# A change to a kernel

A Trainium2 kernel in Tile. Each change is traced through the code before it is run; then its result is given, and at the end why.

## The inputs

From the reference program:

~~~python
kernel_name = 'mk_adj_resnorm_d4_adj_512_a15b75'
~~~

The reference program's inputs, by name, type and shape:

~~~text
x: float32 [128, 128, 512]
adj: float32 [128, 128]
L0_gnn_b: float32 [128]
L1_gnn_Wq: float32 [512, 512]
L1_gnn_bq: float32 [512]
L1_gnn_Wk: float32 [512, 512]
L1_gnn_bk: float32 [512]
L1_gnn_Wv: float32 [512, 512]
L1_gnn_bv: float32 [512]
L1_gnn_Wo: float32 [512, 512]
L1_gnn_bo: float32 [512]
L2_gnn_W: float32 [512, 512]
L2_gnn_a: float32 [1024, 1]
L2_gnn_beta: float32 [1]
L3_gnn_weight: float32 [512, 512]
L3_gnn_bias: float32 [512]
~~~

## The kernel

This version passes the check below.

~~~python
from contextlib import ExitStack
import concourse.bass as bass
import concourse.tile as tile
from concourse import mybir
from concourse.masks import make_identity
from concourse._compat import with_exitstack
F32 = mybir.dt.float32
AF = mybir.ActivationFunctionType
ALU = mybir.AluOpType
AX = mybir.AxisListType
P = 128
S = 32
Q = P // S
EPS = 1e-5
TINY = 1.1754944e-38
STRIDE = 26.010
PLACE = {
    "LD": -51.04, "ST0": -21.84, "A": 0.00, "R": 3.27, "P0": 4.29, "AP0": 6.24, "MX1": 7.17,
    "MX2": 11.19, "TX": 18.91, "QK0": 47.48, "QE0": 49.33, "QK1": 50.16, "QE1": 52.47,
    "QK2": 58.50, "QE2": 60.35, "QK3": 67.17, "QE3": 69.02, "V": 94.91, "SC": 98.41,
    "VE": 98.53, "M": 99.62, "SM1": 100.87, "SMS": 102.08, "EXP": 103.43, "SM2": 105.41,
    "SMN": 109.08, "MS1": 110.43, "MS2": 113.43, "TS": 121.70, "O": 134.56, "OE": 135.70,
    "C1": 136.41, "Y": 141.76, "Y1": 145.32, "P1": 146.97, "AP1": 148.29, "L": 149.66,
    "E": 155.93, "E1": 156.18, "EE": 157.55, "E2": 158.85, "BT": 160.42, "BE": 160.69,
    "GT": 161.59, "GE": 163.11, "U": 164.27, "U1": 167.89, "UE": 168.70, "U2": 169.45,
    "UP": 170.26, "U3": 172.86, "P2": 174.18, "AP2": 175.50, "NX": 179.26, "NE": 180.33,
    "C3": 180.33, "Z": 182.93, "Z1": 188.34, "P3": 190.02, "AP3": 191.34, "OUT": 195.06,
}
@with_exitstack
def kernel_body(
    ctx: ExitStack,
    tc: tile.TileContext,
    x: bass.AP,
    adj: bass.AP,
    b0: bass.AP,
    wq: bass.AP,
    bq: bass.AP,
    wk: bass.AP,
    bk: bass.AP,
    wv: bass.AP,
    bv: bass.AP,
    wo: bass.AP,
    bo: bass.AP,
    w2: bass.AP,
    a2: bass.AP,
    beta: bass.AP,
    w3: bass.AP,
    b3: bass.AP,
    out: bass.AP,
):
    nc = tc.nc
    B, N, D = x.shape
    H = 8
    HD = D // H
    C = D // P
    assert N == P and D == 512 and B % 2 == 0
    QK_SCALE = 1.0 / HD**0.5
    ALPHA = 0.2
    const = ctx.enter_context(tc.tile_pool(name="const", bufs=1))
    work = ctx.enter_context(tc.tile_pool(name="work", bufs=2))
    small = ctx.enter_context(tc.tile_pool(name="small", bufs=4))
    dram = ctx.enter_context(
        tc.tile_pool(name="dram", bufs=2, space=bass.MemoryType.DRAM)
    )
    psum = ctx.enter_context(
        tc.tile_pool(name="psum", bufs=2, space=bass.MemoryType.PSUM)
    )
    def mm_tile(name):
        return psum.tile([P, 512], F32, tag="mm", name=name, bufs=4)
    def tr_tile(name):
        return psum.tile([P, C, P], F32, tag="tr", name=name, bufs=2)
    def tiny(name, n, size=1):
        return small.tile([P, size], F32, tag=name, name=f"{name}_{n}")
    adj_sb = const.tile([P, P], F32, tag="adj", name="adj_sb")
    nc.sync.dma_start(out=adj_sb, in_=adj)
    b0_sb = const.tile([P, 1], F32, tag="b0", name="b0_sb")
    nc.scalar.dma_start(out=b0_sb, in_=b0.rearrange("(p o) -> p o", o=1))
    xg = {}
    def load(b):
        xg[b] = work.tile([P, D], F32, tag="xg", name=f"xg_{b}", bufs=4)
        nc.sync.dma_start(out=xg[b], in_=x[b])
    load(0)
    load(1)
    def weight(w, name):
        t = const.tile([P, C, D], F32, tag=name, name=name)
        nc.sync.dma_start(out=t, in_=w.rearrange("(c p) f -> p c f", p=P))
        return t
    def turned_weight(w, name):
        t = const.tile([P, C, D], F32, tag=name, name=name)
        v = w.rearrange("(q c s) f -> q s c f", q=Q, s=S)
        for q in range(Q):
            nc.sync.dma_start(out=t[q * S : (q + 1) * S], in_=v[q])
        return t
    def column(v, name):
        t = const.tile([P, C], F32, tag=name, name=name)
        nc.scalar.dma_start(out=t, in_=v.rearrange("(c p) -> p c", p=P))
        return t
    def row(v, offset, size, name, pool=const, tag=None):
        t = pool.tile([P, size], F32, tag=tag or name, name=name)
        nc.scalar.dma_start(
            out=t,
            in_=bass.AP(
                tensor=v.tensor, offset=v.offset + offset, ap=[[0, P], [1, size]]
            ),
        )
        return t
    wq_sb = turned_weight(wq, "wq_sb")
    wk_sb = turned_weight(wk, "wk_sb")
    wv_sb = turned_weight(wv, "wv_sb")
    wo_sb = weight(wo, "wo_sb")
    w2_sb = weight(w2, "w2_sb")
    w3_sb = weight(w3, "w3_sb")
    bq_sb = column(bq, "bq_sb")
    bk_sb = column(bk, "bk_sb")
    bv_sb = column(bv, "bv_sb")
    bo_bc = row(bo, 0, D, "bo_bc")
    a_bc = [row(a2, i * D, D, f"a{i}_bc", work, "junk") for i in range(2)]
    beta_c = row(beta, 0, 1, "beta_c")
    b3_bc = row(b3, 0, D, "b3_bc")
    ident = const.tile([P, P], F32, tag="ident", name="ident")
    make_identity(nc, ident)
    neg_half = const.tile([P, 1], F32, tag="neg_half", name="neg_half")
    nc.gpsimd.memset(neg_half, -0.5)
    beta_id = const.tile([P, P], F32, tag="beta_id", name="beta_id")
    def transposed(src, name):
        ps = tr_tile(f"ps_{name}")
        nc.tensor.transpose(ps[:, 0, :], src, ident)
        t = const.tile([P, P], F32, tag=name, name=name)
        nc.vector.tensor_copy(t, ps[:, 0, :])
        return t
    adjT = transposed(adj_sb, "adjT")
    mask = const.tile([P, P], F32, tag="mask", name="mask")
    naT = const.tile([P, P], F32, tag="naT", name="naT")
    wa_bc = [
        const.tile([P, D], F32, tag=f"wa{i}", name=f"wa{i}_bc") for i in range(2)
    ]
    def prepare_mask():
        nc.vector.tensor_scalar(mask, adj_sb, -1.0, 1.0, op0=ALU.mult, op1=ALU.add)
        nc.vector.tensor_scalar(mask, mask, -1e9, None, op0=ALU.mult)
    def prepare_norm():
        deg = tiny("deg", 0)
        nc.vector.tensor_reduce(deg, adj_sb, AX.X, ALU.add)
        pos = tiny("pos", 0)
        nc.vector.tensor_scalar(pos, deg, 0.0, None, op0=ALU.is_gt)
        dis = tiny("dis", 0)
        nc.vector.tensor_scalar(dis, deg, TINY, None, op0=ALU.max)
        nc.gpsimd.tensor_tensor(dis, dis, neg_half, ALU.pow)
        nc.vector.tensor_tensor(dis, dis, pos, ALU.mult)
        na = work.tile([P, P], F32, tag="e", name="na_rows")
        nc.vector.tensor_scalar(na, adj_sb, dis, None, op0=ALU.mult)
        ps = tr_tile("ps_naT")
        nc.tensor.transpose(ps[:, 0, :], na, ident)
        nc.vector.tensor_scalar(naT, ps[:, 0, :], dis, None, op0=ALU.mult)
    def prepare_row():
        ps = mm_tile("ps_bo")
        for k in range(C):
            nc.tensor.matmul(
                ps,
                lhsT=bv_sb[:, k : k + 1].to_broadcast([P, P]),
                rhs=wo_sb[:, k, :],
                start=(k == 0),
                stop=(k == C - 1),
            )
        nc.vector.tensor_tensor(bo_bc, ps, bo_bc, ALU.add)
    def prepare_logits():
        nc.vector.tensor_scalar(beta_id, ident, beta_c, None, op0=ALU.mult)
        for i in range(2):
            col = tiny(f"wa_col{i}", 0, C)
            for c in range(C):
                prod = work.tile([P, D], F32, tag="m", name=f"prod_{i}_{c}")
                nc.vector.scalar_tensor_tensor(
                    prod,
                    w2_sb[:, c, :],
                    1.0,
                    a_bc[i],
                    op0=ALU.mult,
                    op1=ALU.mult,
                    accum_out=col[:, c : c + 1],
                )
            ps = tr_tile(f"ps_wa{i}")
            for c in range(C):
                nc.tensor.transpose(
                    ps[:, c, :], col[:, c : c + 1].to_broadcast([P, P]), ident
                )
            nc.vector.tensor_copy(wa_bc[i], ps.rearrange("p c f -> p (c f)"))
    mean_var, scale_shift = {}, {}
    r0, x1, dx, xT, qT, kT, pqk = {}, {}, {}, {}, {}, {}, {}
    scores, probs, sums, dp, sT, v, oT = {}, {}, {}, {}, {}, {}, {}
    x2, s12, e, bT, gT, pu, m, x3, nx, o = ({} for _ in range(10))
    def stats(t, key):
        st = tiny("st", key, 6)
        nc.vector.bn_stats(st, t)
        mean_var[key] = tiny("mv", key, 2)
        nc.vector.bn_aggr(mean_var[key], st)
    def norm(key, shift=None):
        mv = mean_var.pop(key)
        rstd = tiny("rstd", key)
        nc.gpsimd.tensor_scalar(rstd, mv[:, 1:2], EPS, None, op0=ALU.add)
        nc.gpsimd.tensor_tensor(rstd, rstd, neg_half, ALU.pow)
        mean = mv[:, 0:1]
        if shift is not None:
            mean = tiny("mean", key)
            nc.gpsimd.tensor_scalar(
                mean, mv[:, 0:1], shift, shift, op0=ALU.add, op1=ALU.subtract
            )
        off = tiny("off", key)
        nc.gpsimd.tensor_scalar(off, mean, rstd, -1.0, op0=ALU.mult, op1=ALU.mult)
        scale_shift[key] = rstd, off
    def apply(dst, src, key):
        rstd, off = scale_shift.pop(key)
        nc.scalar.activation(dst, src, AF.Identity, bias=off, scale=rstd)
    def product(ps, lhs, w):
        for k in range(C):
            nc.tensor.matmul(
                ps, lhsT=lhs(k), rhs=w[:, k, :], start=(k == 0), stop=(k == C - 1)
            )
    def ST0(b):
        stats(xg[b], f"l0_{b}")
    def A(b):
        r0[b] = mm_tile(f"ps_a_{b}")
        nc.tensor.matmul(r0[b], lhsT=adjT, rhs=xg[b], start=True, stop=True)
    def R(b):
        ps = r0[b]
        r0[b] = tiny("r", b)
        nc.vector.tensor_reduce(r0[b], ps, AX.X, ALU.max)
        nc.vector.tensor_scalar(r0[b], r0[b], b0_sb, 0.0, op0=ALU.add, op1=ALU.max)
    def P0(b):
        norm(f"l0_{b}", r0.pop(b))
    def AP0(b):
        x1[b] = work.tile([P, D], F32, tag="x1", name=f"x1_{b}", bufs=8)
        apply(x1[b], xg.pop(b), f"l0_{b}")
    def MX1(b):
        dx[b] = dram.tile([P, D], F32, tag="dx", name=f"dx_{b}")
        nc.sync.dma_start(out=dx[b], in_=x1[b])
    def MX2(b):
        t = work.tile([P, Q, P], F32, tag="xB", name=f"xB_{b}")
        src = dx.pop(b)
        for j in range(Q):
            nc.sync.dma_start(
                out=t[j * S : (j + 1) * S],
                in_=src[:, j * P : (j + 1) * P].rearrange("(i s) f -> s i f", s=S),
            )
        dx[b] = t
    def C1(b):
        nc.gpsimd.tensor_tensor(x1[b], x1[b], bo_bc, ALU.add)
    def TX(b):
        if b % 2 == 0:
            xT[b] = work.tile([P, C, 2 * P], F32, tag="xT", name=f"xT_{b}", bufs=3)
            xT[b + 1] = xT[b]
        half = xT[b][:, :, (b % 2) * P : (b % 2 + 1) * P]
        nc.vector.transpose(
            half.rearrange("p c (q s) -> p q c s", s=S),
            dx.pop(b).rearrange("p q (c s) -> p q c s", s=S),
        )
    def QK(b, i):
        b0_ = b - b % 2
        if b % 2 == 0 and i == 0:
            for t, name in ((qT, "qT"), (kT, "kT")):
                t[b] = work.tile([P, C, 2 * P], F32, tag=name, name=f"{name}_{b}")
                t[b + 1] = t[b]
        c = 2 * (b % 2) + i // 2
        dst, w, bias = ((qT, wq_sb, bq_sb), (kT, wk_sb, bk_sb))[i % 2]
        ps = mm_tile(f"ps_qk{i}_{b}")[:, : 2 * P]
        for k in range(C):
            nc.tensor.matmul(
                ps,
                lhsT=w[:, k, c * P : (c + 1) * P],
                rhs=xT[b0_][:, k, :],
                start=(k == 0),
                stop=(k == C - 1),
            )
        pqk[b, i] = dst[b0_][:, c, :], ps, bias[:, c : c + 1]
    def QE(b, i):
        dst, ps, bias = pqk.pop((b, i))
        nc.scalar.activation(dst, ps, AF.Identity, bias=bias)
    def SC(b):
        cols = slice((b % 2) * P, (b % 2 + 1) * P)
        scores[b] = [
            psum.tile([P, H // 2, P], F32, tag="sc", name=f"ps_s_{b}_{par}")
            for par in range(2)
        ]
        for c in range(C):
            for par in range(2):
                rows = slice(par * HD, (par + 1) * HD)
                nc.tensor.matmul(
                    scores[b][par][:, c, :],
                    lhsT=qT[b][rows, c, cols],
                    rhs=kT[b][rows, c, cols],
                    start=True,
                    stop=True,
                )
        qT.pop(b), kT.pop(b)
    def V(b):
        ps = mm_tile(f"ps_v_{b}")
        t = xT.pop(b)
        cols = slice((b % 2) * P, (b % 2 + 1) * P)
        product(ps, lambda k: t[:, k, cols], wv_sb)
        v[b] = ps
    def VE(b):
        t = work.tile([P, D], F32, tag="v", name=f"v_{b}", bufs=3)
        nc.scalar.copy(t, v[b])
        v[b] = t
    def M(b):
        s = work.tile([P, H, P], F32, tag="s", name=f"s_{b}")
        for par, ps in enumerate(scores.pop(b)):
            nc.vector.scalar_tensor_tensor(
                s[:, par * C : (par + 1) * C, :],
                ps,
                QK_SCALE,
                mask[:, None, :].to_broadcast([P, C, P]),
                op0=ALU.mult,
                op1=ALU.add,
            )
        probs[b] = s
    def SM1(b):
        s = probs[b]
        mx = tiny("mx", b, H)
        nc.vector.tensor_reduce(mx, s, AX.X, ALU.max)
        sums[b] = mx
    def SMS(b):
        s, mx = probs[b], sums.pop(b)
        nc.vector.tensor_tensor(
            s, s, mx[:, :, None].to_broadcast([P, H, P]), ALU.subtract
        )
    def EXP(b):
        nc.scalar.activation(probs[b], probs[b], AF.Exp)
    def SM2(b):
        sm = tiny("sm", b, H)
        nc.vector.tensor_reduce(sm, probs[b], AX.X, ALU.add)
        nc.vector.reciprocal(sm, sm)
        sums[b] = sm
    def SMN(b):
        s, sm = probs.pop(b), sums.pop(b)
        t = work.tile([P, Q, H, S], F32, tag="sP", name=f"sP_{b}")
        nc.vector.tensor_tensor(
            t.rearrange("p q h s -> p h q s"),
            s.rearrange("p h (q s) -> p h q s", s=S),
            sm[:, :, None, None].to_broadcast([P, H, Q, S]),
            ALU.mult,
        )
        probs[b] = t
    def MS1(b):
        dp[b] = dram.tile([P, Q, H * S], F32, tag="dp", name=f"dp_{b}")
        nc.sync.dma_start(
            out=dp[b], in_=probs.pop(b).rearrange("p q h s -> p q (h s)")
        )
    def MS2(b):
        t = work.tile([P, Q, H, S], F32, tag="sB", name=f"sB_{b}")
        src = dp.pop(b)
        for j in range(Q):
            nc.sync.dma_start(
                out=t[j * S : (j + 1) * S].rearrange("p q h s -> p q (h s)"),
                in_=src[:, j, :].rearrange("(i s) f -> s i f", s=S),
            )
        dp[b] = t
    def TS(b):
        sT[b] = work.tile([P, H, P], F32, tag="sT", name=f"sT_{b}")
        nc.vector.transpose(
            sT[b].rearrange("p h (q s) -> p q h s", s=S), dp.pop(b)
        )
    def O(b):
        ps = tr_tile(f"ps_o_{b}")
        t, vb = sT.pop(b), v.pop(b)
        for c in range(C):
            for par in range(2):
                h = 2 * c + par
                nc.tensor.matmul(
                    ps[par * HD : (par + 1) * HD, c, :],
                    lhsT=vb[:, h * HD : (h + 1) * HD],
                    rhs=t[:, par * C + c, :],
                    start=True,
                    stop=True,
                )
        oT[b] = ps
    def evacuate(held, b, name):
        t = work.tile([P, C, P], F32, tag=name, name=f"{name}_{b}")
        nc.scalar.copy(t, held[b])
        held[b] = t
    def OE(b):
        evacuate(oT, b, "oT")
    def Y(b):
        ps = mm_tile(f"ps_y_{b}")
        t = oT.pop(b)
        product(ps, lambda k: t[:, k, :], wo_sb)
        x2[b] = ps
    def Y1(b):
        t = work.tile([P, D], F32, tag="x2", name=f"x2_{b}", bufs=3)
        nc.vector.tensor_tensor(t, x2[b], x1.pop(b), ALU.add)
        x2[b] = t
        stats(t, f"l1_{b}")
    def P1(b):
        norm(f"l1_{b}")
    def AP1(b):
        apply(x2[b], x2[b], f"l1_{b}")
    def L(b):
        s12[b] = tiny("s12", b, 2)
        junk = work.tile([P, D], F32, tag="junk", name=f"junk_{b}")
        for i in range(2):
            nc.vector.scalar_tensor_tensor(
                junk,
                x2[b],
                1.0,
                wa_bc[i],
                op0=ALU.mult,
                op1=ALU.mult,
                accum_out=s12[b][:, i : i + 1],
            )
    def E(b):
        ps = tr_tile(f"ps_e_{b}")
        nc.tensor.transpose(ps[:, 0, :], s12[b][:, 1:2].to_broadcast([P, P]), ident)
        e[b] = ps
    def E1(b):
        z = work.tile([P, P], F32, tag="z", name=f"z_{b}")
        nc.vector.tensor_scalar(z, e[b][:, 0, :], s12.pop(b)[:, 0:1], None, op0=ALU.add)
        t = work.tile([P, P], F32, tag="e", name=f"e_{b}")
        nc.vector.scalar_tensor_tensor(t, z, ALPHA, z, op0=ALU.mult, op1=ALU.max)
        nc.vector.tensor_tensor(t, t, adj_sb, ALU.mult)
        nmx = tiny("nmx", b)
        nc.vector.tensor_reduce(nmx, t, AX.X, ALU.max, negate=True)
        e[b] = t, nmx
    def EE(b):
        t, nmx = e[b]
        rs = tiny("rs", b)
        nc.scalar.activation(t, t, AF.Exp, bias=nmx, accum_out=rs)
        e[b] = t, rs
    def E2(b):
        t, rs = e[b]
        nc.vector.reciprocal(rs, rs)
        nc.vector.scalar_tensor_tensor(
            t, t, rs, beta_id, op0=ALU.mult, op1=ALU.add
        )
        e[b] = t
    def BT(b):
        ps = tr_tile(f"ps_bT_{b}")
        nc.tensor.transpose(ps[:, 0, :], e.pop(b), ident)
        bT[b] = ps
    def BE(b):
        t = work.tile([P, P], F32, tag="bT", name=f"bT_{b}")
        nc.scalar.copy(t, bT[b][:, 0, :])
        bT[b] = t
    def GT(b):
        ps = tr_tile(f"ps_gT_{b}")
        t = bT.pop(b)
        for c in range(C):
            nc.tensor.matmul(
                ps[:, c, :],
                lhsT=x2[b][:, c * P : (c + 1) * P],
                rhs=t,
                start=True,
                stop=True,
            )
        gT[b] = ps
    def GE(b):
        evacuate(gT, b, "gT")
    def U(b):
        pu[b] = mm_tile(f"ps_u_{b}")
        t = gT.pop(b)
        product(pu[b], lambda k: t[:, k, :], w2_sb)
    def U1(b):
        m[b] = work.tile([P, D], F32, tag="m", name=f"m_{b}")
        nc.vector.tensor_scalar(m[b], pu[b], 0.0, None, op0=ALU.min)
    def UE(b):
        nc.scalar.activation(m[b], m[b], AF.Exp)
    def U2(b):
        x3[b] = work.tile([P, D], F32, tag="x3", name=f"x3_{b}", bufs=3)
        nc.vector.scalar_tensor_tensor(
            x3[b], m.pop(b), -1.0, pu.pop(b), op0=ALU.add, op1=ALU.max
        )
    def UP(b):
        nc.gpsimd.tensor_tensor(x3[b], x3[b], x2.pop(b), ALU.add)
    def U3(b):
        stats(x3[b], f"l2_{b}")
    def P2(b):
        norm(f"l2_{b}")
    def AP2(b):
        apply(x3[b], x3[b], f"l2_{b}")
    def NX(b):
        ps = tr_tile(f"ps_nx_{b}")
        for c in range(C):
            nc.tensor.matmul(
                ps[:, c, :],
                lhsT=x3[b][:, c * P : (c + 1) * P],
                rhs=naT,
                start=True,
                stop=True,
            )
        nx[b] = ps
    def NE(b):
        evacuate(nx, b, "nx")
    def C3(b):
        nc.gpsimd.tensor_tensor(x3[b], x3[b], b3_bc, ALU.add)
    def Z(b):
        ps = mm_tile(f"ps_z_{b}")
        t = nx.pop(b)
        product(ps, lambda k: t[:, k, :], w3_sb)
        o[b] = ps
    def Z1(b):
        t = work.tile([P, D], F32, tag="o", name=f"o_{b}", bufs=3)
        nc.vector.tensor_tensor(t, o[b], x3.pop(b), ALU.add)
        o[b] = t
        stats(t, f"l3_{b}")
    def P3(b):
        norm(f"l3_{b}")
    def AP3(b):
        apply(o[b], o[b], f"l3_{b}")
    def OUT(b):
        nc.sync.dma_start(out=out[b], in_=o.pop(b))
    steps = {f.__name__: f for f in (
        ST0, A, R, P0, AP0, MX1, MX2, C1, TX, SC, V, VE, M, SM1, SMS, EXP, SM2, SMN, MS1, MS2, TS,
        O, OE, Y, Y1, P1, AP1, L, E, E1, EE, E2, BT, BE, GT, GE, U, U1, UE, U2, UP, U3,
        P2, AP2, NX, NE, C3, Z, Z1, P3, AP3, OUT,
    )}
    for i in range(4):
        steps[f"QK{i}"] = lambda b, i=i: QK(b, i)
        steps[f"QE{i}"] = lambda b, i=i: QE(b, i)
    steps["LD"] = lambda b: load(b) if b >= 2 else None
    order = sorted(
        (b * STRIDE + PLACE[name], name, b) for name in steps for b in range(B)
    )
    order = [
        (PLACE["A"] + 0.5 * STRIDE, "mask", None),
        (PLACE["V"] + 0.5, "row", None),
        (PLACE["L"] - STRIDE, "logits", None),
        (PLACE["NX"] - STRIDE, "norm", None),
        *order,
    ]
    steps["mask"] = lambda _: prepare_mask()
    steps["row"] = lambda _: prepare_row()
    steps["logits"] = lambda _: prepare_logits()
    steps["norm"] = lambda _: prepare_norm()
    with tc.manual_schedule():
        for _, name, b in sorted(order, key=lambda z: z[0]):
            steps[name](b)
_INS = [
    "x",
    "adj",
    "L0_gnn_b",
    "L1_gnn_Wq",
    "L1_gnn_bq",
    "L1_gnn_Wk",
    "L1_gnn_bk",
    "L1_gnn_Wv",
    "L1_gnn_bv",
    "L1_gnn_Wo",
    "L1_gnn_bo",
    "L2_gnn_W",
    "L2_gnn_a",
    "L2_gnn_beta",
    "L3_gnn_weight",
    "L3_gnn_bias",
]
def kernel(**inputs):
    import numpy as np
    import concourse.bacc as bacc
    from concourse.bass_utils import run_bass_kernel_spmd
    nc = bacc.Bacc("TRN2", target_bir_lowering=False, num_devices=1)
    arrays, args = {}, []
    for name in _INS:
        a = np.ascontiguousarray(inputs[name])
        arrays[f"in_{name}"] = a
        args.append(
            nc.dram_tensor(
                f"in_{name}", a.shape, mybir.dt.from_np(a.dtype), kind="ExternalInput"
            ).ap()
        )
    shape = tuple(inputs["x"].shape)
    args.append(nc.dram_tensor("out_x", shape, F32, kind="ExternalOutput").ap())
    with tile.TileContext(nc) as tc:
        kernel_body(tc, *args)
    r = run_bass_kernel_spmd(nc, [arrays], core_ids=[0])
    return r.results[0]["out_x"]
~~~

## The check

Each version is built for the chip and then run in the instruction-level simulator with its race detector on. The run must end, and the outputs must be finite and agree with the reference within bounds. A version can fail by a data race, a semaphore race, a deadlock, NaN or inf, wrong values, a read of memory that it has not written, or a refusal by the build. The simulator fills memory that was never written with NaN and refuses most reads of bytes that still belong to an earlier tile. Tile gives a tile its slot at its first write; tiles of one tag take their slots in the order in which the code first writes them, while other ready work may be reordered; a deadlock over slots is found when the kernel is built.

## Change 1, to the kernel above

~~~diff
--- before.py
+++ after.py
@@ -13,19 +13,161 @@
 Q = P // S
 EPS = 1e-5
 TINY = 1.1754944e-38
-STRIDE = 26.010
-PLACE = {
-    "LD": -51.04, "ST0": -21.84, "A": 0.00, "R": 3.27, "P0": 4.29, "AP0": 6.24, "MX1": 7.17,
-    "MX2": 11.19, "TX": 18.91, "QK0": 47.48, "QE0": 49.33, "QK1": 50.16, "QE1": 52.47,
-    "QK2": 58.50, "QE2": 60.35, "QK3": 67.17, "QE3": 69.02, "V": 94.91, "SC": 98.41,
-    "VE": 98.53, "M": 99.62, "SM1": 100.87, "SMS": 102.08, "EXP": 103.43, "SM2": 105.41,
-    "SMN": 109.08, "MS1": 110.43, "MS2": 113.43, "TS": 121.70, "O": 134.56, "OE": 135.70,
-    "C1": 136.41, "Y": 141.76, "Y1": 145.32, "P1": 146.97, "AP1": 148.29, "L": 149.66,
-    "E": 155.93, "E1": 156.18, "EE": 157.55, "E2": 158.85, "BT": 160.42, "BE": 160.69,
-    "GT": 161.59, "GE": 163.11, "U": 164.27, "U1": 167.89, "UE": 168.70, "U2": 169.45,
-    "UP": 170.26, "U3": 172.86, "P2": 174.18, "AP2": 175.50, "NX": 179.26, "NE": 180.33,
-    "C3": 180.33, "Z": 182.93, "Z1": 188.34, "P3": 190.02, "AP3": 191.34, "OUT": 195.06,
+SIGNAL = 0.12
+class Step:
+    def __init__(self, engine, cost, *after, takes=(), soon=0.0, batches=None):
+        self.engine, self.cost, self.after = engine, cost, after
+        self.takes, self.soon = dict(takes), soon
+        self.batches = batches or (lambda b: True)
+    def buffers(self, b):
+        return {p: r for p, r in self.takes.items() if b % 2 == 0 or p not in PAIRS}
+    def others(self, name, b):
+        if name.endswith("+"):
+            return [(name[:-1], b), (name[:-1], b ^ 1)]
+        if name.endswith("-1"):
+            return [(name[:-2], b - 1)]
+        if name.endswith("-2"):
+            return [(name[:-2], b - 2)]
+        if name.endswith("@"):
+            return [(name[:-1], 0)]
+        return [(name, b)]
+def list_order(steps, rank, pools, n):
+    todo = {(s, b) for s in steps for b in range(n) if steps[s].batches(b)}
+    missing, users, ready = {}, {}, {}
+    for k in todo:
+        missing[k] = set()
+        ready[k] = 0.0
+    for s, b in todo:
+        for a in steps[s].after:
+            a, late = a if isinstance(a, tuple) else (a, 0.0)
+            for k in steps[s].others(a, b):
+                if k in todo:
+                    missing[s, b].add(k)
+                    users.setdefault(k, []).append(((s, b), late))
+    can = {k for k in todo if not missing[k]}
+    free, ends, taken, order = {}, {}, {p: [] for p in pools}, []
+    while todo:
+        best = None
+        for k in can:
+            s = steps[k[0]]
+            t = max(ready[k], free.get(s.engine, 0.0))
+            for p in s.buffers(k[1]):
+                if len(taken[p]) >= pools[p]:
+                    for r in taken[p][-pools[p]]:
+                        t = max(t, ends.get(r, 1e9) + SIGNAL)
+            if t >= 1e9:
+                continue
+            key = (t, rank(*k) if s.engine == "PE" else ready[k] - s.soon, k)
+            if best is None or key < best:
+                best = key
+        t, _, k = best
+        s = steps[k[0]]
+        order.append((t, *k))
+        ends[k] = free[s.engine] = t + s.cost
+        todo.discard(k)
+        can.discard(k)
+        for p, readers in s.buffers(k[1]).items():
+            taken[p].append([r for a in readers for r in s.others(a, k[1])])
+        for u, late in users.get(k, ()):
+            same = steps[u[0]].engine == s.engine and not late
+            ready[u] = max(ready[u], ends[k] + late + (0.0 if same else SIGNAL))
+            missing[u].discard(k)
+            if not missing[u]:
+                can.add(u)
+    return order
+def even(b):
+    return b % 2 == 0
+def first(b):
+    return b == 0
+POOLS = {
+    "mm": 4, "tr": 2, "sc": 1, "xg": 5, "x1": 8, "xB": 2, "xT": 3, "qT": 2, "v": 3, "s": 2,
+    "sP": 2, "sB": 2, "sT": 2, "oT": 2, "x2": 3, "z": 2, "e": 2, "bT": 2, "gT": 2, "m": 2,
+    "x3": 3, "nx": 2, "o": 3, "dx": 2, "dp": 2,
+    "t0": 4, "t1": 4, "t2": 4, "t3": 4, "r": 4,
 }
+PAIRS = ("xT", "qT")
+STEPS = {
+    "MASK": Step("DVE", 0.5, "R", batches=first),
+    "WV": Step("ACT", 1.8, "QE0", batches=first),
+    "WO": Step("ACT", 0.5, "WV", batches=first),
+    "W2": Step("ACT", 1.8, "WO", batches=first),
+    "W3": Step("ACT", 1.0, "W2", batches=first),
+    "ROW": Step("PE", 3.5, ("WO", 12.0), takes={"mm": ("ROW1",)}, batches=first),
+    "ROW1": Step("DVE", 0.7, "ROW", batches=first),
+    "LOG": Step("DVE", 5.7, ("W2", 17.0), batches=first),
+    "LOG1a": Step("PE", 0.45, "LOG", takes={"tr": ("LOG2a",)}, batches=first),
+    "LOG1b": Step("PE", 0.45, "LOG", takes={"tr": ("LOG2b",)}, batches=first),
+    "LOG2a": Step("DVE", 0.65, "LOG1a", batches=first),
+    "LOG2b": Step("DVE", 0.65, "LOG1b", batches=first),
+    "NORM": Step("DVE", 1.2, "MASK", batches=first),
+    "NORM1": Step("PE", 0.2, "NORM", takes={"tr": ("NORM2",)}, batches=first),
+    "NORM2": Step("DVE", 0.3, "NORM1", batches=first),
+    "LD": Step("SP", 0.4, "LD-1", takes={"xg": ("A", "ST0", "AP0")}),
+    "ST0": Step("DVE", 0.87, ("LD", 3.1), takes={"t0": ("AP0",)}),
+    "A": Step("PE", 0.86, ("LD", 3.1), "A-1", takes={"mm": ("R",)}),
+    "R": Step("DVE", 0.9, "A", takes={"r": ("P0",)}),
+    "P0": Step("POOL", 1.5, "ST0", "R"),
+    "AP0": Step("ACT", 0.81, "P0", takes={"x1": ("Y1",)}),
+    "MX1": Step("SP", 0.4, "AP0", takes={"dx": ("MX2",)}),
+    "MX2": Step("SP", 1.8, ("MX1", 2.1), takes={"xB": ("TX",)}),
+    "C1": Step("POOL", 1.3, ("MX2", 2.0), "ROW1@"),
+    "TX": Step("DVE", 0.7, ("MX2", 2.9), "TX-1"),
+    "SC": Step("PE", 1.09, "QE0+", "QE1+", "QE2+", "QE3+", takes={"sc": ("M",)}),
+    "V": Step("PE", 3.45, "TX+", ("WV@", 7.0), takes={"mm": ("VE",)}),
+    "VE": Step("ACT", 0.57, "V", takes={"v": ("O",)}),
+    "M": Step("DVE", 1.25, "SC", "MASK@", takes={"s": ("SMN",)}),
+    "SM1": Step("DVE", 1.21, "M"),
+    "SMS": Step("DVE", 1.23, "SM1"),
+    "EXP": Step("ACT", 1.06, "SMS"),
+    "SM2": Step("DVE", 1.42, "EXP"),
+    "SMN": Step("DVE", 1.23, "SM2", takes={"sP": ("MS1",)}),
+    "MS1": Step("SP", 0.4, "SMN", takes={"dp": ("MS2",)}),
+    "MS2": Step("SP", 1.8, ("MS1", 2.7), takes={"sB": ("TS",)}),
+    "TS": Step("DVE", 1.25, ("MS2", 3.8), takes={"sT": ("O",)}),
+    "O": Step("PE", 1.02, "TS", "VE", takes={"tr": ("OE",)}),
+    "OE": Step("ACT", 0.59, "O", takes={"oT": ("Y",)}),
+    "Y": Step("PE", 3.45, "OE", ("WO@", 9.0), takes={"mm": ("Y1",)}),
+    "Y1": Step("DVE", 1.53, "Y", "C1", takes={"x2": ("UP",), "t1": ("AP1",)}, soon=20),
+    "P1": Step("POOL", 1.2, "Y1", soon=20),
+    "AP1": Step("ACT", 0.81, "P1", soon=20),
+    "L": Step("DVE", 1.54, "AP1", "LOG2a@", "LOG2b@", soon=20),
+    "E": Step("PE", 0.14, "L", takes={"tr": ("E1",)}),
+    "E1": Step("DVE", 1.25, "E", takes={"z": (), "e": ("BT",)}, soon=20),
+    "EE": Step("ACT", 0.58, "E1", soon=20),
+    "E2": Step("DVE", 0.48, "EE", soon=20),
+    "BT": Step("PE", 0.2, "E2", takes={"tr": ("BE",)}),
+    "BE": Step("ACT", 0.27, "BT", takes={"bT": ("GT",)}, soon=20),
+    "GT": Step("PE", 1.0, "BE", takes={"tr": ("GE",)}),
+    "GE": Step("ACT", 0.59, "GT", takes={"gT": ("U",)}, soon=20),
+    "U": Step("PE", 3.45, "GE", ("W2@", 12.0), takes={"mm": ("U2",)}),
+    "U1": Step("DVE", 0.69, "U", takes={"m": ("U2",)}, soon=20),
+    "UE": Step("ACT", 0.63, "U1", soon=20),
+    "U2": Step("DVE", 0.69, "UE", takes={"x3": ("Z1",)}, soon=20),
+    "UP": Step("POOL", 1.26, "U2", soon=20),
+    "U3": Step("DVE", 0.87, "UP", takes={"t2": ("AP2",)}, soon=20),
+    "P2": Step("POOL", 1.2, "U3", soon=20),
+    "AP2": Step("ACT", 0.81, "P2", soon=20),
+    "NX": Step("PE", 0.92, "AP2", "NORM2@", takes={"tr": ("NE",)}),
+    "NE": Step("ACT", 0.59, "NX", takes={"nx": ("Z",)}, soon=20),
+    "C3": Step("POOL", 1.5, "NX"),
+    "Z": Step("PE", 3.45, "NE", ("W3@", 17.0), takes={"mm": ("Z1",)}),
+    "Z1": Step("DVE", 1.56, "Z", "C3", takes={"o": ("OUT",), "t3": ("AP3",)}),
+    "P3": Step("POOL", 1.2, "Z1"),
+    "AP3": Step("ACT", 0.81, "P3"),
+    "OUT": Step("SP", 0.4, "AP3"),
+}
+STEPS["TX"].takes = {"xT": ("V+", "QK0+", "QK1+", "QK2+", "QK3+")}
+STEPS["QK0"] = Step("PE", 1.73, "TX+", takes={"mm": ("QE0",), "qT": ("SC+",)})
+for i in (1, 2, 3):
+    STEPS[f"QK{i}"] = Step("PE", 1.73, "TX+", f"QK{i-1}", takes={"mm": (f"QE{i}",)})
+for i in range(4):
+    STEPS[f"QE{i}"] = Step("ACT", 0.47, f"QK{i}")
+ROW = "Y QK3 V SC QK0 NX QK1 E A Z BT O GT QK2 U".split()
+LAG = dict(Y=6, QK3=3, V=4, SC=4, QK0=2, NX=7, QK1=2, E=6, A=0, Z=7, BT=6, O=5, GT=6, QK2=2, U=6)
+def rank(name, b):
+    if name not in LAG:
+        return -1.0
+    return b + LAG[name] + ROW.index(name) / len(ROW)
 @with_exitstack
 def kernel_body(
     ctx: ExitStack,
@@ -76,21 +218,21 @@
     b0_sb = const.tile([P, 1], F32, tag="b0", name="b0_sb")
     nc.scalar.dma_start(out=b0_sb, in_=b0.rearrange("(p o) -> p o", o=1))
     xg = {}
-    def load(b):
-        xg[b] = work.tile([P, D], F32, tag="xg", name=f"xg_{b}", bufs=4)
+    def LD(b):
+        xg[b] = work.tile([P, D], F32, tag="xg", name=f"xg_{b}", bufs=POOLS["xg"])
         nc.sync.dma_start(out=xg[b], in_=x[b])
-    load(0)
-    load(1)
     def weight(w, name):
         t = const.tile([P, C, D], F32, tag=name, name=name)
-        nc.sync.dma_start(out=t, in_=w.rearrange("(c p) f -> p c f", p=P))
-        return t
+        return t, lambda: nc.scalar.dma_start(
+            out=t, in_=w.rearrange("(c p) f -> p c f", p=P)
+        )
     def turned_weight(w, name):
         t = const.tile([P, C, D], F32, tag=name, name=name)
         v = w.rearrange("(q c s) f -> q s c f", q=Q, s=S)
-        for q in range(Q):
-            nc.sync.dma_start(out=t[q * S : (q + 1) * S], in_=v[q])
-        return t
+        def fetch():
+            for q in range(Q):
+                nc.scalar.dma_start(out=t[q * S : (q + 1) * S], in_=v[q])
+        return t, fetch
     def column(v, name):
         t = const.tile([P, C], F32, tag=name, name=name)
         nc.scalar.dma_start(out=t, in_=v.rearrange("(c p) -> p c", p=P))
@@ -104,19 +246,28 @@
             ),
         )
         return t
-    wq_sb = turned_weight(wq, "wq_sb")
-    wk_sb = turned_weight(wk, "wk_sb")
-    wv_sb = turned_weight(wv, "wv_sb")
-    wo_sb = weight(wo, "wo_sb")
-    w2_sb = weight(w2, "w2_sb")
-    w3_sb = weight(w3, "w3_sb")
+    wq_sb, fetch_q = turned_weight(wq, "wq_sb")
+    wk_sb, fetch_k = turned_weight(wk, "wk_sb")
+    wv_sb, fetch_v = turned_weight(wv, "wv_sb")
+    wo_sb, fetch_o = weight(wo, "wo_sb")
+    w2_sb, fetch_2 = weight(w2, "w2_sb")
+    w3_sb, fetch_3 = weight(w3, "w3_sb")
+    fetch_q()
+    fetch_k()
     bq_sb = column(bq, "bq_sb")
     bk_sb = column(bk, "bk_sb")
-    bv_sb = column(bv, "bv_sb")
-    bo_bc = row(bo, 0, D, "bo_bc")
-    a_bc = [row(a2, i * D, D, f"a{i}_bc", work, "junk") for i in range(2)]
-    beta_c = row(beta, 0, 1, "beta_c")
-    b3_bc = row(b3, 0, D, "b3_bc")
+    rows = {}
+    def WO():
+        fetch_o()
+        rows["bv"] = column(bv, "bv_sb")
+        rows["bo"] = row(bo, 0, D, "bo_bc")
+    def W2():
+        fetch_2()
+        rows["a"] = [row(a2, i * D, D, f"a{i}_bc", work, "junk") for i in range(2)]
+        rows["beta"] = row(beta, 0, 1, "beta_c")
+    def W3():
+        fetch_3()
+        rows["b3"] = row(b3, 0, D, "b3_bc")
     ident = const.tile([P, P], F32, tag="ident", name="ident")
     make_identity(nc, ident)
     neg_half = const.tile([P, 1], F32, tag="neg_half", name="neg_half")
@@ -134,10 +285,11 @@
     wa_bc = [
         const.tile([P, D], F32, tag=f"wa{i}", name=f"wa{i}_bc") for i in range(2)
     ]
-    def prepare_mask():
+    prep = {}
+    def MASK():
         nc.vector.tensor_scalar(mask, adj_sb, -1.0, 1.0, op0=ALU.mult, op1=ALU.add)
         nc.vector.tensor_scalar(mask, mask, -1e9, None, op0=ALU.mult)
-    def prepare_norm():
+    def NORM():
         deg = tiny("deg", 0)
         nc.vector.tensor_reduce(deg, adj_sb, AX.X, ALU.add)
         pos = tiny("pos", 0)
@@ -148,53 +300,64 @@
         nc.vector.tensor_tensor(dis, dis, pos, ALU.mult)
         na = work.tile([P, P], F32, tag="e", name="na_rows")
         nc.vector.tensor_scalar(na, adj_sb, dis, None, op0=ALU.mult)
-        ps = tr_tile("ps_naT")
-        nc.tensor.transpose(ps[:, 0, :], na, ident)
-        nc.vector.tensor_scalar(naT, ps[:, 0, :], dis, None, op0=ALU.mult)
-    def prepare_row():
+        prep["na"] = na, dis
+    def NORM1():
+        prep["ps_na"] = tr_tile("ps_naT")
+        nc.tensor.transpose(prep["ps_na"][:, 0, :], prep["na"][0], ident)
+    def NORM2():
+        nc.vector.tensor_scalar(
+            naT, prep["ps_na"][:, 0, :], prep["na"][1], None, op0=ALU.mult
+        )
+    def ROW():
         ps = mm_tile("ps_bo")
         for k in range(C):
             nc.tensor.matmul(
                 ps,
-                lhsT=bv_sb[:, k : k + 1].to_broadcast([P, P]),
+                lhsT=rows["bv"][:, k : k + 1].to_broadcast([P, P]),
                 rhs=wo_sb[:, k, :],
                 start=(k == 0),
                 stop=(k == C - 1),
             )
-        nc.vector.tensor_tensor(bo_bc, ps, bo_bc, ALU.add)
-    def prepare_logits():
-        nc.vector.tensor_scalar(beta_id, ident, beta_c, None, op0=ALU.mult)
+        prep["bo"] = ps
+    def ROW1():
+        nc.vector.tensor_tensor(rows["bo"], prep["bo"], rows["bo"], ALU.add)
+    def LOG():
+        nc.vector.tensor_scalar(beta_id, ident, rows["beta"], None, op0=ALU.mult)
         for i in range(2):
-            col = tiny(f"wa_col{i}", 0, C)
+            col = prep[i] = tiny(f"wa_col{i}", 0, C)
             for c in range(C):
                 prod = work.tile([P, D], F32, tag="m", name=f"prod_{i}_{c}")
                 nc.vector.scalar_tensor_tensor(
                     prod,
                     w2_sb[:, c, :],
                     1.0,
-                    a_bc[i],
+                    rows["a"][i],
                     op0=ALU.mult,
                     op1=ALU.mult,
                     accum_out=col[:, c : c + 1],
                 )
-            ps = tr_tile(f"ps_wa{i}")
-            for c in range(C):
-                nc.tensor.transpose(
-                    ps[:, c, :], col[:, c : c + 1].to_broadcast([P, P]), ident
-                )
-            nc.vector.tensor_copy(wa_bc[i], ps.rearrange("p c f -> p (c f)"))
+    def LOG1(i):
+        ps = prep["wa", i] = tr_tile(f"ps_wa{i}")
+        for c in range(C):
+            nc.tensor.transpose(
+                ps[:, c, :], prep[i][:, c : c + 1].to_broadcast([P, P]), ident
+            )
+    def LOG2(i):
+        nc.vector.tensor_copy(
+            wa_bc[i], prep["wa", i].rearrange("p c f -> p (c f)")
+        )
     mean_var, scale_shift = {}, {}
     r0, x1, dx, xT, qT, kT, pqk = {}, {}, {}, {}, {}, {}, {}
     scores, probs, sums, dp, sT, v, oT = {}, {}, {}, {}, {}, {}, {}
     x2, s12, e, bT, gT, pu, m, x3, nx, o = ({} for _ in range(10))
     def stats(t, key):
-        st = tiny("st", key, 6)
+        st = tiny(f"st{key[1]}", key, 6)
         nc.vector.bn_stats(st, t)
-        mean_var[key] = tiny("mv", key, 2)
+        mean_var[key] = tiny(f"mv{key[1]}", key, 2)
         nc.vector.bn_aggr(mean_var[key], st)
     def norm(key, shift=None):
         mv = mean_var.pop(key)
-        rstd = tiny("rstd", key)
+        rstd = tiny(f"rstd{key[1]}", key)
         nc.gpsimd.tensor_scalar(rstd, mv[:, 1:2], EPS, None, op0=ALU.add)
         nc.gpsimd.tensor_tensor(rstd, rstd, neg_half, ALU.pow)
         mean = mv[:, 0:1]
@@ -203,7 +366,7 @@
             nc.gpsimd.tensor_scalar(
                 mean, mv[:, 0:1], shift, shift, op0=ALU.add, op1=ALU.subtract
             )
-        off = tiny("off", key)
+        off = tiny(f"off{key[1]}", key)
         nc.gpsimd.tensor_scalar(off, mean, rstd, -1.0, op0=ALU.mult, op1=ALU.mult)
         scale_shift[key] = rstd, off
     def apply(dst, src, key):
@@ -227,7 +390,7 @@
     def P0(b):
         norm(f"l0_{b}", r0.pop(b))
     def AP0(b):
-        x1[b] = work.tile([P, D], F32, tag="x1", name=f"x1_{b}", bufs=8)
+        x1[b] = work.tile([P, D], F32, tag="x1", name=f"x1_{b}", bufs=POOLS["x1"])
         apply(x1[b], xg.pop(b), f"l0_{b}")
     def MX1(b):
         dx[b] = dram.tile([P, D], F32, tag="dx", name=f"dx_{b}")
@@ -242,7 +405,7 @@
             )
         dx[b] = t
     def C1(b):
-        nc.gpsimd.tensor_tensor(x1[b], x1[b], bo_bc, ALU.add)
+        nc.gpsimd.tensor_tensor(x1[b], x1[b], rows["bo"], ALU.add)
     def TX(b):
         if b % 2 == 0:
             xT[b] = work.tile([P, C, 2 * P], F32, tag="xT", name=f"xT_{b}", bufs=3)
@@ -384,7 +547,7 @@
         product(ps, lambda k: t[:, k, :], wo_sb)
         x2[b] = ps
     def Y1(b):
-        t = work.tile([P, D], F32, tag="x2", name=f"x2_{b}", bufs=3)
+        t = work.tile([P, D], F32, tag="x2", name=f"x2_{b}", bufs=POOLS["x2"])
         nc.vector.tensor_tensor(t, x2[b], x1.pop(b), ALU.add)
         x2[b] = t
         stats(t, f"l1_{b}")
@@ -462,7 +625,7 @@
     def UE(b):
         nc.scalar.activation(m[b], m[b], AF.Exp)
     def U2(b):
-        x3[b] = work.tile([P, D], F32, tag="x3", name=f"x3_{b}", bufs=3)
+        x3[b] = work.tile([P, D], F32, tag="x3", name=f"x3_{b}", bufs=POOLS["x3"])
         nc.vector.scalar_tensor_tensor(
             x3[b], m.pop(b), -1.0, pu.pop(b), op0=ALU.add, op1=ALU.max
         )
@@ -488,7 +651,7 @@
     def NE(b):
         evacuate(nx, b, "nx")
     def C3(b):
-        nc.gpsimd.tensor_tensor(x3[b], x3[b], b3_bc, ALU.add)
+        nc.gpsimd.tensor_tensor(x3[b], x3[b], rows["b3"], ALU.add)
     def Z(b):
         ps = mm_tile(f"ps_z_{b}")
         t = nx.pop(b)
@@ -505,32 +668,23 @@
         apply(o[b], o[b], f"l3_{b}")
     def OUT(b):
         nc.sync.dma_start(out=out[b], in_=o.pop(b))
-    steps = {f.__name__: f for f in (
-        ST0, A, R, P0, AP0, MX1, MX2, C1, TX, SC, V, VE, M, SM1, SMS, EXP, SM2, SMN, MS1, MS2, TS,
-        O, OE, Y, Y1, P1, AP1, L, E, E1, EE, E2, BT, BE, GT, GE, U, U1, UE, U2, UP, U3,
-        P2, AP2, NX, NE, C3, Z, Z1, P3, AP3, OUT,
+    do = {f.__name__: f for f in (
+        LD, ST0, A, R, P0, AP0, MX1, MX2, C1, TX, SC, V, VE, M, SM1, SMS, EXP, SM2, SMN, MS1,
+        MS2, TS, O, OE, Y, Y1, P1, AP1, L, E, E1, EE, E2, BT, BE, GT, GE, U, U1, UE, U2, UP,
+        U3, P2, AP2, NX, NE, C3, Z, Z1, P3, AP3, OUT,
     )}
     for i in range(4):
-        steps[f"QK{i}"] = lambda b, i=i: QK(b, i)
-        steps[f"QE{i}"] = lambda b, i=i: QE(b, i)
-    steps["LD"] = lambda b: load(b) if b >= 2 else None
-    order = sorted(
-        (b * STRIDE + PLACE[name], name, b) for name in steps for b in range(B)
-    )
-    order = [
-        (PLACE["A"] + 0.5 * STRIDE, "mask", None),
-        (PLACE["V"] + 0.5, "row", None),
-        (PLACE["L"] - STRIDE, "logits", None),
-        (PLACE["NX"] - STRIDE, "norm", None),
-        *order,
-    ]
-    steps["mask"] = lambda _: prepare_mask()
-    steps["row"] = lambda _: prepare_row()
-    steps["logits"] = lambda _: prepare_logits()
-    steps["norm"] = lambda _: prepare_norm()
+        do[f"QK{i}"] = lambda b, i=i: QK(b, i)
+        do[f"QE{i}"] = lambda b, i=i: QE(b, i)
+    do["WV"] = lambda b: fetch_v()
+    for f in (MASK, NORM, NORM1, NORM2, WO, W2, W3, ROW, ROW1, LOG):
+        do[f.__name__] = lambda b, f=f: f()
+    for i in range(2):
+        do[f"LOG1{'ab'[i]}"] = lambda b, i=i: LOG1(i)
+        do[f"LOG2{'ab'[i]}"] = lambda b, i=i: LOG2(i)
     with tc.manual_schedule():
-        for _, name, b in sorted(order, key=lambda z: z[0]):
-            steps[name](b)
+        for _, name, b in list_order(STEPS, rank, POOLS, B):
+            do[name](b)
 _INS = [
     "x",
     "adj",
~~~

### Trace

1. Inventory, in diff order.
 - Header: `STRIDE`/`PLACE` give way to `Step`, `list_order`, `POOLS`, `STEPS`, `ROW`, `LAG`, `rank`.
 - `LD`: tag `xg`, 4 to 5 slots, all batches through the step list.
 - `weight`/`turned_weight`: return a tile and a fetch on the scalar queue. `fetch_q`, `fetch_k` run at once; V, O, 2, 3 run as steps.
 - `bv`, `bo`, `a`, `beta`, `b3` are allocated in `WO`, `W2`, `W3` and kept in `rows`.
 - `prepare_*` split into `MASK`, `NORM/1/2`, `ROW/1`, `LOG/1/2`; tags `e`, `tr`, `mm`, `m`, `junk`.
 - Stats tags split by layer: `st0..3`, `mv0..3`, `rstd0..3`, `off0..3`.
 - `x1`, `x2`, `x3` take slot counts from `POOLS` (8, 3, 3, unchanged). `C1`, `C3` read `rows`. The final loop walks `list_order`.

2. Names. The global `ROW` is a list and `def ROW()` is local to `kernel_body`; `rank` is a module function and sees the list. `key[1]` of `"l0_3"` is `"0"`, so the tags are `st0` and so on. `do` holds every key of `STEPS`: the tuple, QK/QE, `WV`, the ten prep functions, and `LOG1a/b`, `LOG2a/b`. `others("A-1", 0)` gives `("A", -1)`, dropped by `if k in todo`. `b ^ 1` stays in range because B is even.

3. Space, bytes per partition. Const: six weights 49152, `bo`+`b3` 4096, `wa` 4096, six 512-byte tiles 3072, six small 192; 60608. Work: xg 10240, junk 4096, x1 16384, xB 4096, xT 12288, qT+kT 16384, v 6144, s/sP/sB/sT 32768, oT 4096, x2 6144, z/e/bT 3072, gT 4096, m 4096, x3 6144, nx 4096, o 6144; 140288. Small: 28 tags x 4 x 32 = 3584. Total 204480. The Trainium skill's SBUF page puts about 208 KiB in reach, leaving about 8,300. PSUM is 4+2+2 = 8 banks, exactly the eight that exist.

4. Who writes before the first read, under the new emission order? `ROW` is listed after `WO`, which fetches `wo_sb` and fills `rows["bv"]`, `rows["bo"]`. `C1` names `"ROW1@"`. `LOG` names `W2`, which fills `a`, `beta` and `w2_sb`. `V` names `WV@`, `Y` names `WO@`, `U` `W2@`, `Z` `W3@`. `M` names `MASK@`, `NX` names `NORM2@`, `L` both LOG2. `E2` reads `beta_id`, behind `L`, hence behind `LOG`. `C3` names only `NX`, yet reads `rows["b3"]` from `W3`. `W3` is ready once `W2` is issued, a few microseconds of model time after `QE0(0)`; `NX(0)` lies behind QK, softmax, two DMA hops and the whole middle layer. The ACT key `ready - soon` can let steps with `soon=20` pass `W3`, but those need `AP1(0)`, and `L(0)` needs `W2` plus 17. `W3` comes first.

5. Does any slot taker get emitted before a later reader of the old tile? `list_order` skips a candidate while `ends.get(r, 1e9)` is unset for the readers of `taken[p][-pools[p]]`. Each list must therefore cover the last accessor. `xg`: A, ST0, AP0, all three. `x1`: Y1, behind C1, behind MX2 and MX1. `x2`: UP, behind GT and L. `x3`: Z1, behind C3, behind NX. `U` in `mm`: U2, after U1. `xT`: V and QK0..3 of both batches. `qT`: SC of both; `kT` follows it. `sc` is counted as 1 because SC takes both slots together, read by M. `e`: BT. All last accessors are covered, so each slot wait points at an already emitted instruction.

6. Allocations not counted in `POOLS`. `NORM` takes a slot of `e`: its reader NORM1 is rank -1 and needs only an early `tr` slot, long before E1(1). `LOG` rotates eight `prod` tiles through `m`; U1(0) lies behind L(0), behind LOG. `a_bc` holds both `junk` slots; L names LOG2, so LOG's reads precede it. `ps_adjT` uses a `tr` slot whose copy is emitted before the list. `mx`/`sm` live inside the two-deep `s`; `s12` inside the three-deep `x2`; `rs`/`nmx` inside `e`. `rstd0`, `off0` are held until AP0 and bounded by `t0` = 4.

7. Python state shared by a pair. `V(even)` does `xT.pop(b)`, while `QK(odd, i)` reads `xT[b0_]`. Nothing in `STEPS` names QK before V. Could V(0) precede QK3(1)? Both need TX+ and an `mm` slot, and QKi's predecessor is on the same engine, so V's t is never smaller. Ranks: QK3(1) = 1+3+1/15 = 4.07; V(0) = 0+4+2/15 = 4.13; QK0..2(1) are near 3.3 to 3.9. QK wins every tie, for any pair, since the ranks shift equally.

8. The sibling hazard: `QK0(odd)` needs `qT[b0_]`, created by `QK0(even)`, with no listed edge. Ranks favour even (2.27 against 3.27), but only the even one takes `qT`. Would it be held by that pool? Pairs 0 and 1 find two free slots. Pair 2 (b=4) needs SC(0) and SC(1). Modelled from QK0(0)=0: pair 0's eight QKs take 14, SC(0) is done near 18.5, M(0) frees `sc` near 20, SC(1) rank 5.2 then beats QK0(3) at 5.27. QK0(4) at 6.27 stands behind about 14 of pair 1 work. In the steady state SC(b-3) has rank b+1.27 against b+2.27. PE carries about 26 per batch, DVE about 19, so M is not late. The slot is free in time by estimate; there is no explicit edge.

9. Can the list itself stall, leaving `best` as None? Y holds `mm` until Y1 gets `x2`, which needs UP(b-3); U holds it until U2 gets `x3`, which needs Z1(b-3). Y(b) ranks b+6, U(b-3) about b+3.9, Z(b-3) about b+4.6; the Y-to-U latency of about 12 is below one 26 period. V(3..6) could hold all four `mm` until O(0), but O uses `tr` and not `mm`, so VE(3) then frees a slot. No four-way hold forms.

10. New accesses on engines: weight DMAs on the scalar queue write SBUF const tiles and cover 128 or 32 partitions. ROW1 and LOG2 are DVE reads of PSUM with one PSUM input each. NORM1/LOG1 are the same transposes. C1's in-place write of `x1` is traced after MX1's read, so the tracked dependence orders it. All are legal.

11. Weighing: slots, writers and space mostly close with explicit lines; `C3`'s read of `rows["b3"]` and `NORM`'s slot of `e` rest on model time. The riskiest new access is QK's use of `xT[b0_]`/`qT[b0_]`, closed by `rank` and by the early release through `SC+`, rather than by a listed dependence. The forecast is a pass, with residual risk in the simulated order for unseen B.

Verdict before the run: it passes the check (chance of passing: 86 in 100).

### Result

The version passed the check. It also gave the right result on a Trainium2 chip.

## Why change 1 passed

A near version deadlocked:

~~~text
DeadlockException: Deadlock detected!
Tile mv_l1_2_924 (needed by I-925, InstBNStatsAggregate from kernel.py::356) is waiting for a slot of tag 'mv' of pool 'small' (bufs=4); all of that tag's slots are held by mv_l0_11_396, mv_l0_12_431, mv_l0_13_788, mv_l0_14_890.
If the tiles on a line above must be live at the same time, raise bufs= for their tag or give some of them another tag.
  line 721, in kernel: with tile.TileContext(nc) as tc:
~~~

From that version to this one (the hunks that bear on the fault; 3 others are left out):

~~~diff
--- before.py
+++ after.py
@@ -84,4 +84,5 @@
     "sP": 2, "sB": 2, "sT": 2, "oT": 2, "x2": 3, "z": 2, "e": 2, "bT": 2, "gT": 2, "m": 2,
     "x3": 3, "nx": 2, "o": 3, "dx": 2, "dp": 2,
+    "t0": 4, "t1": 4, "t2": 4, "t3": 4, "r": 4,
 }
 PAIRS = ("xT", "qT")
@@ -103,7 +104,7 @@
     "NORM2": Step("DVE", 0.3, "NORM1", batches=first),
     "LD": Step("SP", 0.4, "LD-1", takes={"xg": ("A", "ST0", "AP0")}),
-    "ST0": Step("DVE", 0.87, ("LD", 3.1)),
+    "ST0": Step("DVE", 0.87, ("LD", 3.1), takes={"t0": ("AP0",)}),
     "A": Step("PE", 0.86, ("LD", 3.1), "A-1", takes={"mm": ("R",)}),
-    "R": Step("DVE", 0.9, "A"),
+    "R": Step("DVE", 0.9, "A", takes={"r": ("P0",)}),
     "P0": Step("POOL", 1.5, "ST0", "R"),
     "AP0": Step("ACT", 0.81, "P0", takes={"x1": ("Y1",)}),
@@ -127,5 +128,5 @@
     "OE": Step("ACT", 0.59, "O", takes={"oT": ("Y",)}),
     "Y": Step("PE", 3.45, "OE", ("WO@", 9.0), takes={"mm": ("Y1",)}),
-    "Y1": Step("DVE", 1.53, "Y", "C1", takes={"x2": ("UP",)}, soon=20),
+    "Y1": Step("DVE", 1.53, "Y", "C1", takes={"x2": ("UP",), "t1": ("AP1",)}, soon=20),
     "P1": Step("POOL", 1.2, "Y1", soon=20),
     "AP1": Step("ACT", 0.81, "P1", soon=20),
@@ -351,11 +352,11 @@
     x2, s12, e, bT, gT, pu, m, x3, nx, o = ({} for _ in range(10))
     def stats(t, key):
-        st = tiny("st", key, 6)
+        st = tiny(f"st{key[1]}", key, 6)
         nc.vector.bn_stats(st, t)
-        mean_var[key] = tiny("mv", key, 2)
+        mean_var[key] = tiny(f"mv{key[1]}", key, 2)
         nc.vector.bn_aggr(mean_var[key], st)
     def norm(key, shift=None):
         mv = mean_var.pop(key)
-        rstd = tiny("rstd", key)
+        rstd = tiny(f"rstd{key[1]}", key)
         nc.gpsimd.tensor_scalar(rstd, mv[:, 1:2], EPS, None, op0=ALU.add)
         nc.gpsimd.tensor_tensor(rstd, rstd, neg_half, ALU.pow)
~~~

The weak place is the four-slot `mv` tiles. `stats` writes one and only `norm` releases it. `list_order` can run `ST0` far ahead, since `xg` has five slots. In the near version all layers shared tag `mv`, and `ST0` and `Y1` had no statistics entry in `takes`. The message shows the effect: `mv_l1_2` waits while `mv_l0_11` to `mv_l0_14` hold all four slots. Likely the `P0` calls that would release them stand later in the manual order, behind the blocked `Y1(2)`. The message names the holders, not those instructions.

Two edits keep it right. `st{key[1]}`, `mv{key[1]}` and `rstd{key[1]}` give each layer its own slots, so layer 0 cannot take those of layer 1. `takes={"t0": ("AP0",)}` with `"t0": 4` makes `ST0(14)` wait in the list for `AP0(10)`, so the planner never asks for a fifth live tile. `"t1": ("AP1",)` does the same for `Y1`, and `"r": ("P0",)` for `R`.

The rule, from code and message: under a manual order, a slot that a step takes must not be one that only a later instruction on the same engine, or work that waits for the blocked step, can free. The original kernel shared `mv` too, but `"ST0": -21.84` and `"P0": 4.29` are 26.13 apart against a stride of 26.010, so about two layer-0 tiles were live.

The trace in hindsight. The forecast was right. No single step decided it. Step 6 came nearest, with "bounded by `t0` = 4", but it closed only `rstd0` and `off0`; it never tested `mv` across layers, and step 5 leaves `t0` and `t1` out of its list. Step 7, "V's t is never smaller", is false for an even `QK0`, which also takes `qT`, while `V` does not. Step 8, "SC(b-3) has rank b+1.27", should be b+1.2, from b-3+4+3/15; the order it argues stands. Steps 8 and 9 rest on estimated times. The pass settles those doubts, the `C3` and `W3` order and the missing QK edges for the B that was run; other values of B are not run.

To carry over. When a planner generates a manual order, check that every rotating tag, small statistics tiles included, is counted with its true last accessor, or is bounded in another way, as in step 6. Check also that an early stage cannot fill a tag that a later stage shares.
